# Re-banking the PSUM tiles of the source-ranking phase and shortening its pipeline lags to match

A Trainium2 kernel in raw Bass, reviewed for correctness before it was run.

## The reference

~~~python
import numpy as np
import jax
import jax.numpy as jnp
def _softmax(x, axis=-1):
    return jax.nn.softmax(x, axis=axis)
def _gelu(x):
    return jax.nn.gelu(x, approximate=True)
def _silu(x):
    return jax.nn.silu(x)
def _sigmoid(x):
    return jax.nn.sigmoid(x)
def _layernorm(x, axis=-1, eps=1e-05):
    m = jnp.mean(x, axis=axis, keepdims=True)
    v = jnp.var(x, axis=axis, keepdims=True)
    return (x - m) / jnp.sqrt(v + eps)
def _scatter_add(tgt, idx, src, axis=0):
    return tgt.at[idx].add(src)
def _segment_sum(src, seg, n):
    return jax.ops.segment_sum(src, seg, n)
kernel_name = 'mk_gnn_preln_d4_gnn_r32_5ce2f7'
def setup_inputs(seed: int=0):
    np.random.seed(seed)
    _w = jnp.asarray
    def _rec_inputs():
        import jax
        import jax.numpy as jnp
        _gk = jax.random.key(seed)
        x = -0.0006008 + 1.001 * jax.random.normal(jax.random.fold_in(_gk, 1), (50000, 256), jnp.float32)
        src = jax.random.randint(jax.random.fold_in(_gk, 2), (50000,), 0, 50000, jnp.int32)
        dst = jnp.minimum((50000 * jax.random.uniform(jax.random.fold_in(_gk, 3), (50000,)) ** 2.0).astype(jnp.int32), 49999)
        _o = jnp.argsort(dst, stable=True)
        src = src[_o]
        dst = dst[_o]
        edge_attr_2 = jax.random.uniform(jax.random.fold_in(_gk, 12), (50000, 2), jnp.float32, 0.0, 1)
        edge_weight = jax.random.uniform(jax.random.fold_in(_gk, 14), (50000,), jnp.float32, 0.0, 1)
        return (x, src, dst, edge_attr_2, edge_weight)
    x, src, dst, edge_attr_2, edge_weight = _rec_inputs()
    def _L0_gnn_setup():
        import jax, jax.numpy as jnp
        import numpy as np
        N_NODES = 10000
        N_EDGES = 10000
        D_IN = 256
        D_OUT = 256
        MAX_NORM = 0.95
        def _expmap0(u):
            un = jnp.linalg.norm(u, axis=-1, keepdims=True)
            un_c = jnp.maximum(un, 1e-15)
            return jnp.tanh(un_c) * u / un_c
        key = jax.random.key(seed)
        ks = jax.random.split(key, 7)
        x = jax.random.normal(ks[0], (N_NODES, D_IN), dtype=jnp.float32)
        edge_index = jax.random.randint(ks[1], (2, N_EDGES), 0, N_NODES, dtype=jnp.int64)
        W = jax.random.normal(ks[2], (D_OUT, D_IN), dtype=jnp.float32) * (1.0 / np.sqrt(D_IN))
        b = jax.random.normal(ks[3], (D_OUT,), dtype=jnp.float32) * 0.02
        mag_w = jax.random.normal(ks[4], (1, D_IN), dtype=jnp.float32) * 0.02
        mag_b = jax.random.normal(ks[5], (1,), dtype=jnp.float32) * 0.02
        attn_w = jax.random.normal(ks[6], (1, 2 * D_OUT), dtype=jnp.float32) * (1.0 / np.sqrt(2 * D_OUT))
        return {'x': x, 'edge_index': edge_index, 'W': W, 'b': b, 'mag_w': mag_w, 'mag_b': mag_b, 'attn_w': attn_w}
    _L0_gnn_all = _L0_gnn_setup()
    _L0_gnn_in = {k: v for k, v in _L0_gnn_all.items() if k in ('W', 'b', 'mag_w', 'mag_b', 'attn_w')}
    del _L0_gnn_all
    def _L1_gnn_setup():
        import jax, jax.numpy as jnp
        import numpy as np
        N_NODES = 3125
        N_EDGES = 100000
        D_IN = 256
        D_OUT = 256
        key = jax.random.key(seed)
        k1, k2, k3, k4, k5, k6 = jax.random.split(key, 6)
        x = jax.random.normal(k1, (N_NODES, D_IN), dtype=jnp.float32)
        edge_src = jax.random.randint(k2, (N_EDGES,), 0, N_NODES, dtype=jnp.int64)
        edge_dst = jax.random.randint(k3, (N_EDGES,), 0, N_NODES, dtype=jnp.int64)
        adj_vals = jax.random.uniform(k4, (N_EDGES,), dtype=jnp.float32)
        bound = 2.0 * np.sqrt(6.0 / (D_IN + D_OUT))
        w_nbr = jax.random.uniform(k5, (D_IN, D_OUT), dtype=jnp.float32, minval=-bound, maxval=bound)
        w_own = jax.random.uniform(k6, (D_IN, D_OUT), dtype=jnp.float32, minval=-bound, maxval=bound)
        bias = jnp.zeros((D_OUT,), dtype=jnp.float32)
        return {'x': x, 'edge_src': edge_src, 'edge_dst': edge_dst, 'adj_vals': adj_vals, 'w_nbr': w_nbr, 'w_own': w_own, 'bias': bias}
    _L1_gnn_all = _L1_gnn_setup()
    _L1_gnn_in = {k: v for k, v in _L1_gnn_all.items() if k in ('w_nbr', 'w_own', 'bias')}
    del _L1_gnn_all
    def _L2_gnn_setup():
        import jax, jax.numpy as jnp
        import numpy as np
        N_NODES = 10000
        N_EDGES = 10000
        D_IN = 256
        D_OUT = 256
        NEG_SLOPE = 0.2
        key = jax.random.key(seed)
        ks = jax.random.split(key, 8)
        feature = jax.random.normal(ks[0], (N_NODES, D_IN), dtype=jnp.float32)
        src = jax.random.randint(ks[1], (N_EDGES,), 0, N_NODES, dtype=jnp.int32)
        dst = jax.random.randint(ks[2], (N_EDGES,), 0, N_NODES, dtype=jnp.int32)
        s = 1.0 / np.sqrt(D_IN)
        W_s = jax.random.normal(ks[3], (D_OUT, D_IN), dtype=jnp.float32) * s
        W_t = jax.random.normal(ks[4], (D_OUT, D_IN), dtype=jnp.float32) * s
        W_attn = jax.random.normal(ks[5], (1, D_OUT), dtype=jnp.float32) * (1.0 / np.sqrt(D_OUT))
        W_fc = jax.random.normal(ks[6], (D_OUT, D_IN), dtype=jnp.float32) * s
        b_fc = jnp.zeros((D_OUT,), dtype=jnp.float32)
        return {'feature': feature, 'src': src, 'dst': dst, 'W_s': W_s, 'W_t': W_t, 'W_attn': W_attn, 'W_fc': W_fc, 'b_fc': b_fc}
    _L2_gnn_all = _L2_gnn_setup()
    _L2_gnn_in = {k: v for k, v in _L2_gnn_all.items() if k in ('W_s', 'W_t', 'W_attn', 'W_fc', 'b_fc')}
    del _L2_gnn_all
    def _L3_gnn_setup():
        import jax, jax.numpy as jnp
        import numpy as np
        N_NODES = 3125
        N_EDGES = 50000
        IN_FEATS = 256
        OUT_FEATS = 64
        NUM_HEADS = 4
        key = jax.random.key(seed)
        k_h, k_adj, k_dir, k_wf, k_wr, k_af = jax.random.split(key, 6)
        h = jax.random.normal(k_h, (N_NODES, IN_FEATS), dtype=jnp.float32)
        adj = jax.random.randint(k_adj, (2, N_EDGES), 0, N_NODES, dtype=jnp.int64)
        bit = jax.random.randint(k_dir, (N_EDGES,), 0, 2).astype(jnp.float32)
        direction = jnp.stack([bit, 1.0 - bit], axis=1)
        s_w = float(np.sqrt(6.0 / (IN_FEATS + OUT_FEATS)))
        s_a = float(np.sqrt(6.0 / (NUM_HEADS + OUT_FEATS)))
        W_forward = jax.random.uniform(k_wf, (OUT_FEATS, IN_FEATS), jnp.float32, -s_w, s_w)
        W_reverse = jax.random.uniform(k_wr, (OUT_FEATS, IN_FEATS), jnp.float32, -s_w, s_w)
        attn_forward = jax.random.uniform(k_af, (1, NUM_HEADS, OUT_FEATS), jnp.float32, -s_a, s_a)
        return {'h': h, 'adj': adj, 'direction': direction, 'W_forward': W_forward, 'W_reverse': W_reverse, 'attn_forward': attn_forward}
    _L3_gnn_all = _L3_gnn_setup()
    _L3_gnn_in = {k: v for k, v in _L3_gnn_all.items() if k in ('W_forward', 'W_reverse', 'attn_forward')}
    del _L3_gnn_all
    return {'x': x, 'src': src, 'dst': dst, 'edge_attr_2': edge_attr_2, 'edge_weight': edge_weight, 'L0_gnn_W': _L0_gnn_in['W'], 'L0_gnn_b': _L0_gnn_in['b'], 'L0_gnn_mag_w': _L0_gnn_in['mag_w'], 'L0_gnn_mag_b': _L0_gnn_in['mag_b'], 'L0_gnn_attn_w': _L0_gnn_in['attn_w'], 'L1_gnn_w_nbr': _L1_gnn_in['w_nbr'], 'L1_gnn_w_own': _L1_gnn_in['w_own'], 'L1_gnn_bias': _L1_gnn_in['bias'], 'L2_gnn_W_s': _L2_gnn_in['W_s'], 'L2_gnn_W_t': _L2_gnn_in['W_t'], 'L2_gnn_W_attn': _L2_gnn_in['W_attn'], 'L2_gnn_W_fc': _L2_gnn_in['W_fc'], 'L2_gnn_b_fc': _L2_gnn_in['b_fc'], 'L3_gnn_W_forward': _L3_gnn_in['W_forward'], 'L3_gnn_W_reverse': _L3_gnn_in['W_reverse'], 'L3_gnn_attn_forward': _L3_gnn_in['attn_forward']}
def reference(x, src, dst, edge_attr_2, edge_weight, L0_gnn_W, L0_gnn_b, L0_gnn_mag_w, L0_gnn_mag_b, L0_gnn_attn_w, L1_gnn_w_nbr, L1_gnn_w_own, L1_gnn_bias, L2_gnn_W_s, L2_gnn_W_t, L2_gnn_W_attn, L2_gnn_W_fc, L2_gnn_b_fc, L3_gnn_W_forward, L3_gnn_W_reverse, L3_gnn_attn_forward):
    import jax
    import jax.numpy as jnp
    def _L0_gnn_ref(x, edge_index, W, b, mag_w, mag_b, attn_w):
        import jax, jax.numpy as jnp
        import numpy as np
        N_NODES = 10000
        N_EDGES = 10000
        D_IN = 256
        D_OUT = 256
        MAX_NORM = 0.95
        def _expmap0(u):
            un = jnp.linalg.norm(u, axis=-1, keepdims=True)
            un_c = jnp.maximum(un, 1e-15)
            return jnp.tanh(un_c) * u / un_c
        N = x.shape[0]
        F_out = W.shape[0]
        h_raw = x @ W.T + b
        h_dir = h_raw / jnp.maximum(jnp.linalg.norm(h_raw, axis=-1, keepdims=True), 1e-12)
        h_mag = jax.nn.sigmoid(x @ mag_w.T + mag_b) * 1.5
        h = h_dir * h_mag
        src, tgt = (edge_index[0], edge_index[1])
        h_src = h[src]
        h_tgt = h[tgt]
        a_s, a_t = (attn_w[0, :F_out], attn_w[0, F_out:])
        scores = h_src @ a_s + h_tgt @ a_t
        mx = jnp.maximum(jax.ops.segment_max(scores, tgt, num_segments=N), -1000000000.0)
        ex = jnp.exp(scores - mx[tgt])
        se = jax.ops.segment_sum(ex, tgt, num_segments=N)
        attn_weights = ex / (se[tgt] + 1e-10)
        agg = jax.ops.segment_sum(h_src * attn_weights[:, None], tgt, num_segments=N)
        h_combined = h + agg
        h_poincare = _expmap0(h_combined)
        norms = jnp.linalg.norm(h_poincare, axis=1, keepdims=True)
        return jnp.where(norms > MAX_NORM, h_poincare * (MAX_NORM / (norms + 1e-08)), h_poincare)
    def _L1_gnn_ref(x, edge_src, edge_dst, adj_vals, w_nbr, w_own, bias):
        import jax, jax.numpy as jnp
        import numpy as np
        N_NODES = 3125
        N_EDGES = 100000
        D_IN = 256
        D_OUT = 256
        h = x @ w_nbr
        msgs = adj_vals[:, None] * h[edge_src]
        agg = jax.ops.segment_sum(msgs, edge_dst, num_segments=x.shape[0])
        return agg + x @ w_own + bias
    def _L2_gnn_ref(feature, src, dst, W_s, W_t, W_attn, W_fc, b_fc):
        import jax, jax.numpy as jnp
        import numpy as np
        N_NODES = 10000
        N_EDGES = 10000
        D_IN = 256
        D_OUT = 256
        NEG_SLOPE = 0.2
        n = feature.shape[0]
        proj_s = feature @ W_s.T
        proj_t = feature @ W_t.T
        z = proj_s[src] + proj_t[dst]
        z = jnp.where(z >= 0, z, NEG_SLOPE * z)
        e = (z @ W_attn.T)[:, 0]
        m = jax.ops.segment_max(e, src, num_segments=n)
        m = jnp.where(jnp.isfinite(m), m, 0.0)
        e_exp = jnp.exp(e - m[src])
        denom = jax.ops.segment_sum(e_exp, src, num_segments=n)
        alpha = e_exp / denom[src]
        msg = feature[src] * alpha[:, None]
        agg = jax.ops.segment_sum(msg, dst, num_segments=n)
        return agg @ W_fc.T + b_fc
    def _L3_gnn_ref(h, adj, direction, W_forward, W_reverse, attn_forward):
        import jax, jax.numpy as jnp
        import numpy as np
        N_NODES = 3125
        N_EDGES = 50000
        IN_FEATS = 256
        OUT_FEATS = 64
        NUM_HEADS = 4
        N = h.shape[0]
        H = attn_forward.shape[1]
        h_fwd = h @ W_forward.T
        h_rev = h @ W_reverse.T
        src, dst = (adj[0], adj[1])
        messages = h_fwd[src] * direction[:, 0:1] + h_rev[src] * direction[:, 1:2]
        scores = jnp.einsum('ef,hf->eh', messages, attn_forward[0])
        scores = jax.nn.leaky_relu(scores, negative_slope=0.2)
        exp_scores = jnp.exp(scores - scores.max(axis=0, keepdims=True))
        sum_exp = jax.ops.segment_sum(exp_scores, dst, num_segments=N)
        norm = exp_scores / (sum_exp[dst] + 1e-10)
        outs = [jax.ops.segment_sum(messages * norm[:, hd:hd + 1], dst, num_segments=N) for hd in range(H)]
        out = jnp.stack(outs, axis=1)
        return out.reshape(N, -1)
    edge_index = jnp.stack([src, dst])
    h = jnp.maximum(_layernorm(x, axis=-1), 0.0)
    x = x + _L0_gnn_ref(h, edge_index, L0_gnn_W, L0_gnn_b, L0_gnn_mag_w, L0_gnn_mag_b, L0_gnn_attn_w)
    h = jnp.maximum(_layernorm(x, axis=-1), 0.0)
    x = x + _L1_gnn_ref(h, src, dst, edge_weight, L1_gnn_w_nbr, L1_gnn_w_own, L1_gnn_bias)
    h = jnp.maximum(_layernorm(x, axis=-1), 0.0)
    x = x + _L2_gnn_ref(h, src, dst, L2_gnn_W_s, L2_gnn_W_t, L2_gnn_W_attn, L2_gnn_W_fc, L2_gnn_b_fc)
    h = jnp.maximum(_layernorm(x, axis=-1), 0.0)
    x = x + _L3_gnn_ref(h, edge_index, edge_attr_2, L3_gnn_W_forward, L3_gnn_W_reverse, L3_gnn_attn_forward)
    return x
_drawn_inputs = setup_inputs
def setup_inputs(seed=0):
    import zlib
    import numpy as np
    out = dict(_drawn_inputs(seed))
    spreads = {'L1_gnn_bias': (0.0, 0.1), 'L2_gnn_b_fc': (0.0, 0.1)}
    factors = {'L0_gnn_b': 44.899, 'L0_gnn_mag_w': 85.48, 'L0_gnn_attn_w': 200.0, 'L2_gnn_W_s': 63.496}
    for name, (base, spread) in spreads.items():
        noise = np.random.default_rng([zlib.crc32(name.encode()), seed]).standard_normal(out[name].shape)
        drawn = base * np.exp(spread * noise) if base else spread * noise
        out[name] = jnp.asarray(drawn.astype(out[name].dtype))
    for name, factor in factors.items():
        out[name] = (out[name] * factor).astype(out[name].dtype)
    return out
~~~

## The kernel before

This version failed with a data race:

~~~text
PsumBankConflict: PSUM bank conflict (core 0): Activation READ(rank_src_turn) and the earlier PE WRITE(rank_src_turn) both use PSUM bank 1, partitions 0-31, and nothing orders them: the earlier instruction is PE instruction #2071 and engine Activation is only synchronized with PE instructions through #2070. Two engines may not access one 2048-byte PSUM bank within the same 32-partition quadrant at the same time, reads included and whether or not their bytes overlap (here partitions 0-127 on PE and 0-127 on Activation): the bank is one single-ported RAM per partition and the hardware does not arbitrate. On trn2 the NEFF runs to completion and NRT reports TRAINIUM_NC_ERROR_TYPE_PSUM_COLLISION (NRT_EXEC_COMPLETED_WITH_ERR, code 1004), a colliding read can return corrupted data and a colliding Activation or DVE write is mostly dropped; measured for every pairing of a PE write, an Activation read or write and a DVE read or write in one block, clean across quadrants and across banks. Order the two with a semaphore wait, or put them on different banks. (neuron-cc's scheduler fences such pairs, in a pass concourse does not run; Tile serializes the accesses to each PSUM bank.)
[cut]
~~~

Parts that the change does not touch are left out, as marked.

~~~python
from contextlib import ExitStack
import concourse.bass as bass
from concourse import mybir
ALU = mybir.AluOpType
ACT = mybir.ActivationFunctionType
AX = mybir.AxisListType
F32 = mybir.dt.float32
BF16 = mybir.dt.bfloat16
I32 = mybir.dt.int32
P = 128
U = 8
R = 16
BANKS = 8
D = 256
FAR = 1e30
class Phase:
    def __init__(self, nc, name):
        self.nc, self.name, self.sems, self.ctx = nc, name, [], ExitStack()
    def sb(self, name, shape, dt=F32):
        return self.ctx.enter_context(self.nc.sbuf_tensor(f"{self.name}_{name}", shape, dt))
    def ps(self, name, shape, dt=F32):
        return self.ctx.enter_context(self.nc.psum_tensor(f"{self.name}_{name}", shape, dt))
    def sem(self, name):
        self.sems.append(self.nc.alloc_semaphore(f"{self.name}_{name}"))
# ... lines 25 to 67 left out
def load_edges(nc, k, a, rows):
    ph = Phase(nc, "load")
    E, TC, B = k.E, k.TC, k.TC // P
# ... lines 71 to 96 left out
    with nc.Block() as block:
# ... lines 98 to 103 left out
        def _(sp):
# ... lines 105 to 110 left out
            for at_rows, b, lo, hi in before_runs():
                sp.dma_start(prev_i[at_rows, b:b + 1],
                             a["dst"][(lo - 1) * P:(hi - 1) * P].rearrange("(n w) -> n w", w=P)[:, P - 1:P],
                             allow_slow_non_contiguous=True).then_inc(landed, 16)
            sp.wait_ge(rows_made, 5)
            for b in range(B):
# ... lines 117 to 121 left out
        def _(dve):
# ... lines 123 to 140 left out
            for n in range(5):
                dve.wait_ge(turn, n + 1)
                nc.vector.tensor_copy(k.fields[:, :, n], turned[n][:]).then_inc(s_done, 1)
        @block.tensor
        def _(pe):
            pe.wait_ge(cast, 4)
            pe.wait_ge(landed, n_landed)
            for n, t in enumerate([raw[0], raw[1], raw[2], part[0], part[1]]):
                for b in range(B):
                    ins = nc.tensor.transpose(turned[n][:, b * P:(b + 1) * P], t[:, b, :], k.ident[:])
                ins.then_inc(turn, 1)
            pe.wait_ge(step, 4)
            nc.tensor.matmul(p_falls[0:1, 0:1], most[:], k.ones[:, 0:1], start=True, stop=True).then_inc(summed, 1)
    ph.close()
def rank_phase(nc, k, name, key, payload, width, target, only_if):
    ph = Phase(nc, name)
    NI, NT, NTH = k.NT // U, k.NT, k.NT
# ... lines 158 to 172 left out
    p_rank = [ph.ps(f"rank{n}", [P, 512]) for n in range(2)]
    p_add = [ph.ps(f"add{n}", [P, 512]) for n in range(2)]
    digits, hist_hot, hist_mm = ph.sem("digits"), ph.sem("hist_hot"), ph.sem("hist_mm")
    prefix, prefix_mm, low_hot, high_hot = ph.sem("prefix"), ph.sem("prefix_mm"), ph.sem("low_hot"), ph.sem("high_hot")
    turned, copied, same, masked = ph.sem("turned"), ph.sem("copied"), ph.sem("same"), ph.sem("masked")
    ranked, added, advanced, picked_n = ph.sem("ranked"), ph.sem("added"), ph.sem("advanced"), ph.sem("picked_n")
    index_ready, row_ready, turn_pool = ph.sem("index_ready"), ph.sem("row_ready"), ph.sem("turn_pool")
    stored = ph.sem_per_slot("stored")
    def engaged(engine):
        return engine.If(engine.value_load(only_if[0:1, 0:1], min_val=0, max_val=1) > 0)
    def hots(i, j, first, which, sem_low, sem_high, mm):
        t = i * U + j
        nc.vector.tensor_scalar(at_low[j][:], k.ramp[:, 0:P], columns(low, t), None, ALU.is_equal).then_inc(sem_low, 1)
        nc.vector.tensor_scalar(at_high[j][:], k.ramp[:, 0:NTH], columns(high, t), None, ALU.is_equal).then_inc(sem_high, 1)
    with nc.Block() as block:
        @block.vector
        def _(dve):
            with engaged(dve):
# ... lines 191 to 206 left out
                dve.wait_ge(prefix_mm, 1)
                chain(nc.vector.tensor_copy(below[:], p_rank[0][:, 0:NTH]))
                chain(nc.vector.tensor_tensor_scan(upto[:], p_rank[1][:, 0:NTH], zeros[:], 0.0, ALU.add, ALU.add))
                chain(nc.vector.tensor_tensor(below[:], below[:], upto[:], ALU.add))
                chain(nc.vector.tensor_tensor(starts[0][:], below[:], p_rank[1][:, 0:NTH], ALU.subtract))
                dve.sem_inc(prefix, 1)
                def tiles(i, first):
                    for j in range(U):
                        t = i * U + j
                        if not first:
                            dve.wait_ge(ranked, t - U + 1)
                            dve.wait_ge(added, t - U + 1)
                            dve.wait_ge(picked_n, t - U + 1)
                        hots(i, j, first, 0, low_hot, high_hot, None)
                    for j in range(U):
                        t = i * U + j
                        dve.wait_ge(same, t + 1)
                        if not first or j >= 2:
                            dve.wait_ge(ranked, t - 1)
                        nc.vector.tensor_tensor(earlier[j % 2][:], p_same[j % 2][:, 0:P], k.before[:], ALU.mult).then_inc(masked, 1)
                        dve.wait_ge(added, t + 1)
                        if not first or j >= 1:
# ... lines 229 to 234 left out
                        if not first or j >= 2:
                            dve.wait_ge(picked_n, t - 1)
                        if not first:
                            dve.wait_ge(index_ready, t - U + 1)
                        nc.vector.tensor_tensor_reduce(picked[j % 2][:], at_high[j][:], p_rank[j % 2][:, 0:NTH], 1.0, 0.0,
                                                       ALU.mult, ALU.add, rank_f[:, j:j + 1]).then_inc(picked_n, 1)
                        dve.wait_ge(picked_n, t + 1)
                        if not first:
                            dve.wait_ge(stored[j], i * 16)
# ... lines 244 to 246 left out
        def _(pe):
            with engaged(pe):
                def histogram(i, first):
                    for j in range(U):
                        pe.wait_ge(hist_hot, (i * U + j + 1) * 2)
                        nc.tensor.matmul(p_count, at_low[j][:], at_high[j][:], start=first and j == 0, stop=False,
                                         skip_group_check=True).then_inc(hist_mm, 1)
                peeled(pe, NI, histogram)
                pe.wait_ge(digits, 7)
                nc.tensor.matmul(p_rank[0][:, 0:NTH], k.before[:], counts[:], start=True, stop=True)
                nc.tensor.matmul(p_rank[1][:, 0:NTH], k.ones[:], counts[:], start=True, stop=True).then_inc(prefix_mm, 1)
                def tiles(i, first):
                    def head(j):
                        t = i * U + j
                        pe.wait_ge(low_hot, t + 1)
                        if not first or j >= 2:
                            pe.wait_ge(copied, 2 * (t - 1))
                        nc.tensor.transpose(p_turn[j % 2][:, 0:P], at_low[j][:], k.ident_bf[:]).then_inc(turned, 1)
                    head(0)
                    for j in range(U):
                        t = i * U + j
                        if j + 1 < U:
                            head(j + 1)
                        pe.wait_ge(copied, 2 * (t + 1))
                        if not first or j >= 2:
                            pe.wait_ge(masked, t - 1)
                        nc.tensor.matmul(p_same[j % 2][:, 0:P], low_tb[j % 2][:], low_tb[j % 2][:], start=True,
                                         stop=True).then_inc(same, 1)
                        pe.wait_ge(high_hot, t + 1)
                        if first and j == 0:
                            pe.wait_ge(prefix, 1)
                        if not first or j >= 2:
                            pe.wait_ge(advanced, t - 1)
                        nc.tensor.matmul(p_add[j % 2][:, 0:NTH], at_low[j][:], at_high[j][:], start=True,
                                         stop=True).then_inc(added, 1)
                        if not first or j >= 2:
                            pe.wait_ge(picked_n, t - 1)
                        if not first or j >= 1:
                            pe.wait_ge(advanced, t)
                        nc.tensor.matmul(p_rank[j % 2][:, 0:NTH], low_t[j % 2][:], starts[j % 2][:], start=True, stop=False)
                        pe.wait_ge(masked, t + 1)
                        nc.tensor.matmul(p_rank[j % 2][:, 0:NTH], earlier[j % 2][:], at_high[j][:], start=False,
                                         stop=True).then_inc(ranked, 1)
                peeled(pe, NI, tiles)
        @block.scalar
        def _(act):
            with engaged(act):
                def tiles(i, first):
                    for j in range(U):
                        t = i * U + j
                        act.wait_ge(turned, t + 1)
                        if not first or j >= 2:
                            act.wait_ge(ranked, t - 1)
                            act.wait_ge(same, t - 1)
                        nc.scalar.copy(low_tb[j % 2][:], p_turn[j % 2][:, 0:P]).then_inc(copied, 1)
                        nc.scalar.copy(low_t[j % 2][:], p_turn[j % 2][:, 0:P]).then_inc(copied, 1)
                        if not first:
                            act.wait_ge(stored[j], i * 16)
                        nc.scalar.copy(row[:, j, :], payload(t)).then_inc(row_ready, 1)
                peeled(act, NI, tiles)
        @block.gpsimd
        def _(pool):
            with engaged(pool):
                def tiles(i, first):
                    for j in range(U):
                        t = i * U + j
                        pool.wait_ge(index_ready, t + 1)
                        pool.sem_inc(turn_pool, 1)
                        pool.wait_ge(row_ready, t + 1)
                        pool.sem_inc(turn_pool, 1)
                        nc.gpsimd.indirect_dma_start(target, bass.IndirectOffsetOnAxis(rank_i[:, j:j + 1], 0), row[:, j, :],
                                                     None, bounds_check=k.NP - 1, oob_is_err=False).then_inc(stored[j], 16)
                peeled(pool, NI, tiles)
                for j in range(U):
                    pool.wait_ge(stored[j], NI * 16)
    ph.close()
def rank_sources(nc, k, pos_out, ends, score):
    ph = Phase(nc, "rank_src")
    NT, NTH, BLOCKS, FOUR, TWO = k.NT, k.NT, k.NT // U, 4, 2 * U
    key_i, part_i = ph.sb("key_i", [P, k.TC], I32), ph.sb("part_i", [P, k.TC], I32)
    high, low = ph.sb("high", [P, k.TC]), ph.sb("low", [P, k.TC])
    at_low = ph.sb("at_low", [P, NT, P], BF16)
    at_high = [ph.sb(f"at_high{n}", [P, NTH], BF16) for n in range(U)]
    low_t = [ph.sb(f"low_t{n}", [P, P]) for n in range(U)]
    low_tb = [ph.sb(f"low_tb{n}", [P, P], BF16) for n in range(FOUR)]
    earlier = [ph.sb(f"earlier{n}", [P, P], BF16) for n in range(FOUR)]
    starts = [ph.sb(f"starts{n}", [P, NTH]) for n in range(FOUR)]
    counts, below, upto, zeros = (ph.sb(n, [P, NTH]) for n in ("counts", "below", "upto", "zeros"))
    picked = [ph.sb(f"picked{n}", [P, NTH], BF16) for n in range(2)]
    rank_f = ph.sb("rank_f", [P, U])
    take_src, take_dst = ph.sb("take_src", [P, TWO], I32), ph.sb("take_dst", [P, TWO], I32)
    of_src, of_dst = ph.sb("of_src", [P, TWO, 2]), ph.sb("of_dst", [P, TWO, 2])
    p_run, p_turn, p_same = ph.ps("run", [P, 512]), ph.ps("turn", [P, 1024], BF16), ph.ps("same", [P, 512])
    p_rank = [ph.ps(f"rank{n}", [P, 512]) for n in range(FOUR)]
    digits, hist_low, hist_high, hist_mm = ph.sem("digits"), ph.sem("hist_low"), ph.sem("hist_high"), ph.sem("hist_mm")
    prefix, prefix_mm, high_hot = ph.sem("prefix"), ph.sem("prefix_mm"), ph.sem("high_hot")
    turned, copied_b, copied, same, masked = (ph.sem(n) for n in ("turned", "copied_b", "copied", "same", "masked"))
    ranked, added, snapped, picked_n, rank_kept = (ph.sem(n) for n in ("ranked", "added", "snapped", "picked_n", "rank_kept"))
    indexed, scored, turn_pool = ph.sem("indexed"), ph.sem("scored"), ph.sem("turn_pool")
    got = ph.sem_per_slot("got", 2)
    def after(engine, sem, count):
        if not isinstance(count, int) or count > 0:
            engine.wait_ge(sem, count)
    def walk(engine, stages):
        deepest = max(lag for lag, _ in stages)
        def tile(i, j):
            for lag, stage in stages:
                t = i * U + j - lag
                if isinstance(t, int) and not 0 <= t < NT:
                    continue
                stage(t, (j - lag) % U)
        for c in range(2 * U):
            tile(c // U, c % U)
        with engine.Fori(2, BLOCKS) as i:
            for j in range(U):
                tile(i, j)
        for j in range(deepest):
            tile(BLOCKS, j)
    with nc.Block() as block:
        @block.vector
        def _(dve):
            chain = Chain(dve, digits)
            chain(nc.vector.memset(zeros[:], 0.0))
            chain(nc.vector.tensor_copy(key_i[:], k.fields[:, :, 0]))
            chain(nc.vector.tensor_scalar(part_i[:], key_i[:], 7, None, ALU.logical_shift_right))
            chain(nc.vector.tensor_copy(high[:], part_i[:]))
            chain(nc.vector.tensor_scalar(part_i[:], key_i[:], P - 1, None, ALU.bitwise_and))
            chain(nc.vector.tensor_copy(low[:], part_i[:]))
            def hot_low(t, j):
                nc.vector.tensor_scalar(at_low[:, bass.ds(t, 1), :].rearrange("p o f -> p (o f)"), k.ramp[:, 0:P],
                                        columns(low, t), None, ALU.is_equal).then_inc(hist_low, 1)
            def hot_high(t, j, done):
                nc.vector.tensor_scalar(at_high[j][:], k.ramp[:, 0:NTH], columns(high, t), None, ALU.is_equal).then_inc(done, 1)
            def histogram(t, j):
                hot_low(t, j)
                after(dve, hist_mm, t - U + 1)
                hot_high(t, j, hist_high)
            walk(dve, [(0, histogram)])
            dve.wait_ge(hist_mm, NT)
            chain(nc.vector.tensor_copy(counts[:], p_run[:, 0:NTH]))
            dve.wait_ge(prefix_mm, 1)
            chain(nc.vector.tensor_copy(below[:], p_rank[0][:, 0:NTH]))
            chain(nc.vector.tensor_tensor_scan(upto[:], p_rank[1][:, 0:NTH], zeros[:], 0.0, ALU.add, ALU.add))
            chain(nc.vector.tensor_tensor(below[:], below[:], upto[:], ALU.add))
            chain(nc.vector.tensor_tensor(p_run[:, 0:NTH], below[:], p_rank[1][:, 0:NTH], ALU.subtract))
            dve.sem_inc(prefix, 1)
            def head(t, j):
                after(dve, ranked, t - U + 1)
                after(dve, added, t - U + 1)
                after(dve, picked_n, t - U + 1)
                hot_high(t, j, high_hot)
            def before_in_tile(t, j):
                dve.wait_ge(same, t + 1)
                after(dve, ranked, t - FOUR + 1)
                nc.vector.tensor_tensor(earlier[j % FOUR][:], p_same[:, (j % FOUR) * P:(j % FOUR + 1) * P], k.before[:],
                                        ALU.mult).then_inc(masked, 1)
            def pick(t, j):
                dve.wait_ge(ranked, t + 1)
                dve.wait_ge(high_hot, t + 1)
                after(dve, picked_n, t - 1)
                if j == 0 and not (isinstance(t, int) and t < U):
                    dve.wait_ge(rank_kept, t // U if isinstance(t, int) else (t >> 3))
                nc.vector.tensor_tensor_reduce(picked[j % 2][:], at_high[j][:], p_rank[j % FOUR][:, 0:NTH], 1.0, 0.0,
                                               ALU.mult, ALU.add, rank_f[:, j:j + 1]).then_inc(picked_n, 1)
                if j == U - 1:
                    dve.wait_ge(picked_n, t + 1)
                    nc.vector.tensor_copy(columns(pos_out, t - U + 1, U), rank_f[:]).then_inc(rank_kept, 1)
            walk(dve, [(0, head), (3, before_in_tile), (7, pick)])
        @block.tensor
        def _(pe):
            def histogram(t, j):
                pe.wait_ge(hist_low, t + 1)
                pe.wait_ge(hist_high, t + 1)
                nc.tensor.matmul(p_run[:, 0:NTH], at_low[:, bass.ds(t, 1), :].rearrange("p o f -> p (o f)"), at_high[j][:],
                                 start=isinstance(t, int) and t == 0, stop=False, skip_group_check=True).then_inc(hist_mm, 1)
            walk(pe, [(0, histogram)])
            pe.wait_ge(digits, 7)
            nc.tensor.matmul(p_rank[0][:, 0:NTH], k.before[:], counts[:], start=True, stop=True)
            nc.tensor.matmul(p_rank[1][:, 0:NTH], k.ones[:], counts[:], start=True, stop=True).then_inc(prefix_mm, 1)
            pe.wait_ge(prefix, 1)
            def add(t, j):
                pe.wait_ge(high_hot, t + 1)
                pe.wait_ge(snapped, t + 1)
                nc.tensor.matmul(p_run[:, 0:NTH], at_low[:, bass.ds(t, 1), :].rearrange("p o f -> p (o f)"), at_high[j][:],
                                 start=False, stop=False, skip_group_check=True).then_inc(added, 1)
            def turn(t, j):
                after(pe, copied, t - FOUR + 1)
                nc.tensor.transpose(p_turn[:, (j % FOUR) * P:(j % FOUR + 1) * P],
                                    at_low[:, bass.ds(t, 1), :].rearrange("p o f -> p (o f)"), k.ident_bf[:]).then_inc(turned, 1)
            def match(t, j):
                pe.wait_ge(copied_b, t + 1)
                after(pe, masked, t - FOUR + 1)
                nc.tensor.matmul(p_same[:, (j % FOUR) * P:(j % FOUR + 1) * P], low_tb[j % FOUR][:], low_tb[j % FOUR][:],
                                 start=True, stop=True, skip_group_check=True).then_inc(same, 1)
            def rank(t, j):
                pe.wait_ge(copied, t + 1)
                pe.wait_ge(snapped, t + 1)
                after(pe, picked_n, t - FOUR + 1)
                nc.tensor.matmul(p_rank[j % FOUR][:, 0:NTH], low_t[j][:], starts[j % FOUR][:], start=True, stop=False)
                pe.wait_ge(masked, t + 1)
                pe.wait_ge(high_hot, t + 1)
                nc.tensor.matmul(p_rank[j % FOUR][:, 0:NTH], earlier[j % FOUR][:], at_high[j][:], start=False,
                                 stop=True).then_inc(ranked, 1)
            walk(pe, [(2, add), (0, turn), (1, match), (5, rank)])
        @block.scalar
        def _(act):
            act.wait_ge(prefix, 1)
            def snap(t, j):
                after(act, added, t)
                after(act, ranked, t - FOUR + 1)
                nc.scalar.copy(starts[j % FOUR][:], p_run[:, 0:NTH]).then_inc(snapped, 1)
            def copies(t, j):
                act.wait_ge(turned, t + 1)
                after(act, same, t - FOUR + 1)
                nc.scalar.copy(low_tb[j % FOUR][:], p_turn[:, (j % FOUR) * P:(j % FOUR + 1) * P]).then_inc(copied_b, 1)
                after(act, ranked, t - U + 1)
                nc.scalar.copy(low_t[j][:], p_turn[:, (j % FOUR) * P:(j % FOUR + 1) * P]).then_inc(copied, 1)
            walk(act, [(2, snap), (0, copies)])
        @block.gpsimd
        def _(pool):
            def block_of(i, half, uses):
                at = half * U
                nc.gpsimd.tensor_copy(take_src[:, at:at + U], columns(k.src_i, i * U, U)).then_inc(indexed, 1)
                nc.gpsimd.tensor_copy(take_dst[:, at:at + U], columns(k.dst_i, i * U, U)).then_inc(indexed, 1)
                pool.wait_ge(indexed, 2 * (i + 1))
                pool.sem_inc(turn_pool, 1)
                for j in range(at, at + U):
                    nc.gpsimd.indirect_dma_start(of_src[:, j, :], None, ends,
                                                 bass.IndirectOffsetOnAxis(take_src[:, j:j + 1], 0)).then_inc(got[half], 16)
                    nc.gpsimd.indirect_dma_start(of_dst[:, j, :], None, ends,
                                                 bass.IndirectOffsetOnAxis(take_dst[:, j:j + 1], 0)).then_inc(got[half], 16)
            def join(i, half, uses):
                at = half * U
                pool.wait_ge(got[half], 16 * 2 * U * uses)
                nc.gpsimd.tensor_tensor(columns(score, i * U, U), of_src[:, at:at + U, 0], of_dst[:, at:at + U, 1],
                                        ALU.add).then_inc(scored, 1)
                pool.wait_ge(scored, i + 1)
                pool.sem_inc(turn_pool, 1)
            block_of(0, 0, 1)
            block_of(1, 1, 1)
            join(0, 0, 1)
            with pool.Fori(1, BLOCKS // 2) as i:
                block_of(2 * i, 0, i + 1)
                join(2 * i - 1, 1, i)
                block_of(2 * i + 1, 1, i + 1)
                join(2 * i, 0, i + 1)
            if BLOCKS % 2:
                block_of(BLOCKS - 1, 0, BLOCKS // 2 + 1)
            join(2 * (BLOCKS // 2) - 1, 1, BLOCKS // 2)
            if BLOCKS % 2:
                join(BLOCKS - 1, 0, BLOCKS // 2 + 1)
    ph.close()
def segments(nc, k, name, keys, rows, width, same_prev, same_next, whole, field=0):
    ph = Phase(nc, name)
    B = whole.shape[1]
    fields = keys.shape[1]
    got = ph.sb("got", [P, B, width, fields])
    key = got[:, :, :, field]
    prev, nxt = ph.sb("prev", [P, B]), ph.sb("next", [P, B])
    preset, landed, s_done = ph.sem("preset"), ph.sem("landed"), ph.sem("done")
    table = keys.rearrange("(r w) c -> r w c", w=width)
    n_dma = 0
# ... lines 509 to 511 left out
    with nc.Block() as block:
        @block.sync
        def _(sp):
            sp.wait_ge(preset, 3)
            for b in range(B):
# ... lines 517 to 520 left out
                if n > a:
                    sp.dma_start(prev[a:n, b:b + 1], table[r + a - 1:r + n - 1, width - 1, field:field + 1],
                                 allow_slow_non_contiguous=True).then_inc(landed, 16)
                m = min(n, rows - r - 1)
                if m > 0:
                    sp.dma_start(nxt[0:m, b:b + 1], table[r + 1:r + 1 + m, 0, field:field + 1],
                                 allow_slow_non_contiguous=True).then_inc(landed, 16)
        @block.vector
        def _(dve):
# ... lines 530 to 541 left out
def segment_reduce(nc, k, name, val, same_prev, same_next, whole, op, out):
    ph = Phase(nc, name)
    B, W = whole.shape[1], val.shape[2]
# ... lines 545 to 553 left out
    carry = ph.sb("carry", [P, 2, B])
    p_rows = [ph.ps(f"rows{n}", [P, 512]) for n in range(6)]
    p_carry = ph.ps("p_carry", [P, 512])
    step_done, ends_out, rows_in = ph.sem("step"), ph.sem("ends_out"), ph.sem("rows_in")
    F, L = slice(0, W), W - 1
# ... lines 559 to 612 left out
def sorted_edges(nc, k, sorted_rows, dst_keys):
    ph = Phase(nc, "sorted")
    B, NT = k.TC // P, k.NT
    got = ph.sb("got", [P, B, P, 5])
    field = [{1: k.dst_row, 2: k.weight_row}[n] if n in (1, 2) else ph.sb(f"field{n}", [P, B, P]) for n in range(5)]
    turned = [ph.ps(f"turned{n}", [P, B * P]) for n in range(5)]
    preset, landed, split, turn, s_done, kept = (ph.sem(n) for n in ("preset", "landed", "split", "turn", "done", "kept"))
    with nc.Block() as block:
        @block.sync
# ... lines 622 to 634 left out
        def _(dve):
# ... lines 636 to 639 left out
            for n in range(5):
                dve.wait_ge(turn, n + 1)
                nc.vector.tensor_copy(k.fields[:, :, n], turned[n][:]).then_inc(s_done, 1)
        @block.tensor
        def _(pe):
            for n in range(5):
                pe.wait_ge(split, n + 1)
                for b in range(B):
                    ins = nc.tensor.transpose(turned[n][:, b * P:(b + 1) * P], field[n][:, b, :], k.ident[:])
                ins.then_inc(turn, 1)
    ph.close()
def edge_columns(nc, k):
# ... lines 652 to 660 left out
G = 4
ROWS = G * P
class Steps(Chain):
    def __init__(self, engine, sem, turn, each):
        self.engine, self.sem, self.base, self.n, self.each = engine, sem, turn * each, 0, each
    def __call__(self, instruction):
# ... lines 667 to 676 left out
GATHER_LAG = 2
S = 4
# ... lines 679 to 688 left out
def pipeline(engine, groups, stages, apart=0):
# ... lines 690 to 692 left out
    def step(i, c):
        for lag, stage in stages:
            side = (c - lag) % S
            uses = i + (c - lag - side) // S
            H = uses * S + side
# ... lines 698 to 710 left out
def plan(nc, k, dst_row, tables):
    ph = Phase(nc, "plan")
    NT, B, K = k.NT, k.TC // P, k.K
    HALF = (K + 1) // 2
# ... lines 715 to 732 left out
    with nc.Block() as block:
# ... lines 734 to 738 left out
        def _(sp):
            sp.dma_start(ends[:], k.dst_keys.rearrange("(o n w) -> o n w", o=1, w=P)[:, :, P - 1],
                         allow_slow_non_contiguous=True).then_inc(landed, 16)
            sp.wait_ge(kept, 1)
            for table, rows in zip(tables, (places[:].rearrange("o n c -> o (n c)"), needs[:].rearrange("o n c -> o (n c)"),
# ... lines 744 to 822 left out
def by_step(nc, k, name, rows, out):
    ph = Phase(nc, name)
    B, HALF = k.TC // P, (k.K + 1) // 2
# ... lines 826 to 852 left out
def merge(nc, k, name, base, out, table=None, weight=None, heads=None):
    ph = Phase(nc, name)
    NT, K, NI, LAG = k.NT, k.K, k.NT // U, 4
# ... lines 856 to 862 left out
    T = S
# ... lines 864 to 881 left out
    with nc.Block() as block:
# ... lines 883 to 897 left out
        def _(dve):
            def go(i, first, n):
                for j in range(n):
# ... lines 901 to 905 left out
                    else:
                        ins = nc.vector.tensor_scalar(mask[j][:], k.ramp[:, 0:P], columns(k.dst_at, s), columns(weight, s),
                                                      ALU.is_equal, ALU.mult)
                    ins.then_inc(masked, 1)
            in_steps(dve, go)
        @block.tensor
        def _(pe):
# ... lines 913 to 916 left out
            def go(i, first, n):
                at = addresses(pe, places, i * (2 * U), 2 * n)
                for j in range(n):
                    s = i * U + j
                    pe.wait_ge(masked, s + 1)
                    pe.wait_ge(clear, s + 1)
                    nc.tensor.matmul(banks[:, bass.ds(nc.s_assert_within(
                        at[2 * j + 1], 0, (BANKS - 1) * 512, skip_runtime_bounds_check_because=small), D)], mask[j][:], rows[:, bass.ds(at[2 * j], D)],
                                     start=False, stop=False, skip_group_check=True).then_inc(steps, 1)
            in_steps(pe, go)
        @block.scalar
        def _(act):
# ... lines 929 to 933 left out
            def seed(q, g):
                if g == 0:
                    act.wait_ge(held_got[q.h], 16 * (q.i + 1))
                nc.scalar.copy(bank(q, g), held[q.h][:, g, :]).then_inc(seeded, 1)
            at = []
            def flush(q):
# ... lines 940 to 943 left out
                for g in range(G):
                    act.wait_ge(steps, at[q.h * G + g])
                    if g == 0 and not q.new:
                        act.wait_ge(put[q.h], 16 * q.i)
                    nc.scalar.copy(total[q.h][:, g, :], bank(q, g)).then_inc(kept, 1)
                    if seeds:
                        act.wait_ge(kept, G * q.H + g + 1)
# ... lines 951 to 1021 left out
def shares_by_edge(nc, k, shares, out):
    ph = Phase(nc, "share_in")
    NI = k.NT // U
    HALF = U // 2
# ... lines 1026 to 1028 left out
    with nc.Block() as block:
        @block.gpsimd
        def _(pool):
            def tiles(i, first):
                for j in range(U):
                    t = i * U + j
                    if j % HALF == 0:
                        if not first:
                            pool.wait_ge(copied, 2 * i - 1 + j // HALF)
                            pool.sem_inc(turn_pool, 1)
                        nc.gpsimd.tensor_copy(take_i[:, j:j + HALF], columns(k.pos_i, t, HALF)).then_inc(indexed, 1)
# ... lines 1040 to 1045 left out
        def _(dve):
            def tiles(i, first):
                for j in range(U):
                    dve.wait_ge(got_in[j], 16 * (i + 1))
                    if j % HALF == HALF - 1:
                        nc.vector.tensor_copy(columns(out, i * U + j - HALF + 1, HALF), got[:, j - HALF + 1:j + 1]).then_inc(copied, 1)
            peeled(dve, NI, tiles)
    ph.close()
def node_pass(nc, k, layer, x_in, mixed_in=None, tables=()):
# ... lines 1055 to 1095 left out
    with nc.Block() as block:
# ... lines 1097 to 1259 left out
        def _(pe):
            def turn(q, g):
                t = G * q.H + g
                pe.wait_ge(normed, q.H + 1)
# ... lines 1264 to 1291 left out
        def _(act):
# ... lines 1293 to 1304 left out
            def rectify(q, g):
                t = G * q.H + g
                act.wait_ge(turned, t + 1)
                if not q.first:
                    act.wait_ge(product, t - G + 1)
                nc.scalar.activation(h_t[g][:], p_turn[g % 2][:, 0:D], ACT.Relu).then_inc(rectified, 1)
            def work(q):
                if q.first:
                    rectify(q, 0)
                for g in range(G):
# ... lines 1315 to 1324 left out
                    if layer == 2:
                        nc.scalar.copy(out[q.h][:, 0:2, g, :], p_out[0][g % banks][:].rearrange("p (n f) -> p n f", n=2))
                        nc.scalar.copy(out[q.h][:, 2, g, :], p_out[1][g % banks][:, 0:D]).then_inc(out_made, 1)
                    else:
                        width = D if layer == 1 else n_out
                        nc.scalar.copy(out[q.h][:, 0, g, :], p_out[0][g % banks][:, 0:width]).then_inc(out_made, 1)
            def measure(q):
                for g in range(G):
# ... lines 1333 to 1354 left out
def score_pass(nc, k, name, layer, table_src, table_dst=None, out=None, put=None, messages=None):
    ph = Phase(nc, name)
    NI, LAG = k.NT // U, 4
    W = {2: D, 3: 136}[layer]
# ... lines 1359 to 1366 left out
    with nc.Block() as block:
        @block.scalar
        def _(act):
            def index(t, j, late):
                if late is not None:
                    act.wait_ge(got_a[j], 16 * late)
                    if b is not None:
                        act.wait_ge(got_b[j], 16 * late)
                nc.scalar.copy(take_a[:, j:j + 1], columns(k.src_i, t)).then_inc(indexed, 1)
                if b is not None:
                    nc.scalar.copy(take_b[:, j:j + 1], columns(k.dst_i, t)).then_inc(indexed, 1)
            for j in range(LAG):
                index(j, j, None)
# ... lines 1380 to 1388 left out
        def _(pool):
            def store(t, j):
                pool.wait_ge(scored, t + 1)
                pool.sem_inc(turn_pool, 1)
                nc.gpsimd.indirect_dma_start(put, bass.IndirectOffsetOnAxis(pos_i[:, j:j + 1], 0), score[:, j, :],
                                             None, bounds_check=k.NP - 1, oob_is_err=False).then_inc(put_s[j], 16)
            def tiles(i, first):
                for j in range(U):
# ... lines 1397 to 1487 left out
def shares_by_source(nc, k, scores, shares):
    hold = Phase(nc, "by_src")
    W = k.NT
# ... lines 1491 to 1535 left out
def head_powers(nc, k, scores):
    ph = Phase(nc, "head_pow")
    NT = k.NT
# ... lines 1539 to 1566 left out
def head_shares(nc, k, powers):
    hold = Phase(nc, "heads")
    B, NT = k.TC // P, k.NT
# ... lines 1570 to 1619 left out
def weights(nc, k, a):
# ... lines 1621 to 1646 left out
    with nc.Block() as block:
        @block.sync
        def _(sp):
            for to, frm in loads + thin:
                sp.dma_start(to, frm, allow_slow_non_contiguous=True).then_inc(landed, 16)
        @block.tensor
        def _(pe):
# ... lines 1654 to 1675 left out
        def _(dve):
# ... lines 1677 to 1682 left out
            for n in range(4):
                nc.vector.tensor_copy(to[n], p_turn[n][:].rearrange("p (c o) -> p c o", c=2)).then_inc(s_done, 1)
            nc.vector.tensor_copy(k.w3[:, :, 0:P], p_flat[:, 0:2 * P].rearrange("p (c o) -> p c o", c=2)).then_inc(s_done, 1)
            nc.vector.tensor_copy(k.w0[:, :, D + 1:D + 3], p_attn[:, 0:4].rearrange("p (c o) -> p c o", c=2)).then_inc(s_done, 1)
# ... lines 1687 to 1691 left out
def gnn_kernel(nc, a, out, check=None):
# ... lines 1693 to 1697 left out
    B = k.TC // P
    assert k.N == k.E and k.N % G == 0
    def dram(name, shape):
        return nc.dram_tensor(name, shape, F32).ap()
    with ExitStack() as ctx:
        def sb(name, shape, dt=F32):
            return ctx.enter_context(nc.sbuf_tensor(name, shape, dt))
# ... lines 1705 to 1715 left out
        def early(name, shape, dt=F32):
            return until_heads.enter_context(nc.sbuf_tensor(name, shape, dt))
# ... lines 1718 to 1725 left out
        k.plan = [nc.dram_tensor(n, (1, w), I32).ap() for n, w in
# ... lines 1727 to 1793 left out
_INS = ["x", "src", "dst", "edge_attr_2", "edge_weight", "L0_gnn_W", "L0_gnn_b", "L0_gnn_mag_w", "L0_gnn_mag_b",
        "L0_gnn_attn_w", "L1_gnn_w_nbr", "L1_gnn_w_own", "L1_gnn_bias", "L2_gnn_W_s", "L2_gnn_W_t", "L2_gnn_W_attn",
        "L2_gnn_W_fc", "L2_gnn_b_fc", "L3_gnn_W_forward", "L3_gnn_W_reverse", "L3_gnn_attn_forward"]
def kernel(**inputs):
# ... lines 1798 to 1802 left out
    for name in _INS:
        array = np.ascontiguousarray(inputs[name])
        arrays[f"in_{name}"] = array
        aps[name] = nc.dram_tensor(f"in_{name}", array.shape, mybir.dt.from_np(array.dtype), kind="ExternalInput").ap()
    out = nc.dram_tensor("out_0", arrays["in_x"].shape, F32, kind="ExternalOutput").ap()
# ... lines 1808 to 1811 left out
~~~

## The change

The source-ranking phase computes, for each edge, its position in a stable counting sort by source. It is a software pipeline over PE, Activation and DVE, with gathers running on GpSimd. The change gives the transposes, same-bin matches and rank sums two PSUM tiles each, one bank per tile, alternating by tile parity, so that PE can fill one bank while another engine reads the other. The guarding waits are tightened from a depth of four to a depth of two, and the stage lags shrink so that the shallower pipeline still flows.

~~~diff
--- before.py
+++ after.py
@@ -335,10 +335,12 @@
     picked = [ph.sb(f"picked{n}", [P, NTH], BF16) for n in range(2)]
     rank_f = ph.sb("rank_f", [P, U])
     take_src, take_dst = ph.sb("take_src", [P, TWO], I32), ph.sb("take_dst", [P, TWO], I32)
     of_src, of_dst = ph.sb("of_src", [P, TWO, 2]), ph.sb("of_dst", [P, TWO, 2])
-    p_run, p_turn, p_same = ph.ps("run", [P, 512]), ph.ps("turn", [P, 1024], BF16), ph.ps("same", [P, 512])
-    p_rank = [ph.ps(f"rank{n}", [P, 512]) for n in range(FOUR)]
+    p_run = ph.ps("run", [P, 512])
+    p_turn = [ph.ps(f"turn{n}", [P, 1024], BF16) for n in range(2)]
+    p_same = [ph.ps(f"same{n}", [P, 512]) for n in range(2)]
+    p_rank = [ph.ps(f"rank{n}", [P, 512]) for n in range(2)]
     digits, hist_low, hist_high, hist_mm = ph.sem("digits"), ph.sem("hist_low"), ph.sem("hist_high"), ph.sem("hist_mm")
     prefix, prefix_mm, high_hot = ph.sem("prefix"), ph.sem("prefix_mm"), ph.sem("high_hot")
     turned, copied_b, copied, same, masked = (ph.sem(n) for n in ("turned", "copied_b", "copied", "same", "masked"))
     ranked, added, snapped, picked_n, rank_kept = (ph.sem(n) for n in ("ranked", "added", "snapped", "picked_n", "rank_kept"))
@@ -397,22 +399,22 @@
                 hot_high(t, j, high_hot)
             def before_in_tile(t, j):
                 dve.wait_ge(same, t + 1)
                 after(dve, ranked, t - FOUR + 1)
-                nc.vector.tensor_tensor(earlier[j % FOUR][:], p_same[:, (j % FOUR) * P:(j % FOUR + 1) * P], k.before[:],
+                nc.vector.tensor_tensor(earlier[j % FOUR][:], p_same[j % 2][:, 0:P], k.before[:],
                                         ALU.mult).then_inc(masked, 1)
             def pick(t, j):
                 dve.wait_ge(ranked, t + 1)
                 dve.wait_ge(high_hot, t + 1)
                 after(dve, picked_n, t - 1)
                 if j == 0 and not (isinstance(t, int) and t < U):
                     dve.wait_ge(rank_kept, t // U if isinstance(t, int) else (t >> 3))
-                nc.vector.tensor_tensor_reduce(picked[j % 2][:], at_high[j][:], p_rank[j % FOUR][:, 0:NTH], 1.0, 0.0,
+                nc.vector.tensor_tensor_reduce(picked[j % 2][:], at_high[j][:], p_rank[j % 2][:, 0:NTH], 1.0, 0.0,
                                                ALU.mult, ALU.add, rank_f[:, j:j + 1]).then_inc(picked_n, 1)
                 if j == U - 1:
                     dve.wait_ge(picked_n, t + 1)
                     nc.vector.tensor_copy(columns(pos_out, t - U + 1, U), rank_f[:]).then_inc(rank_kept, 1)
-            walk(dve, [(0, head), (3, before_in_tile), (7, pick)])
+            walk(dve, [(0, head), (2, before_in_tile), (4, pick)])
         @block.tensor
         def _(pe):
             def histogram(t, j):
                 pe.wait_ge(hist_low, t + 1)
@@ -429,26 +431,26 @@
                 pe.wait_ge(snapped, t + 1)
                 nc.tensor.matmul(p_run[:, 0:NTH], at_low[:, bass.ds(t, 1), :].rearrange("p o f -> p (o f)"), at_high[j][:],
                                  start=False, stop=False, skip_group_check=True).then_inc(added, 1)
             def turn(t, j):
-                after(pe, copied, t - FOUR + 1)
-                nc.tensor.transpose(p_turn[:, (j % FOUR) * P:(j % FOUR + 1) * P],
+                after(pe, copied, t - 1)
+                nc.tensor.transpose(p_turn[j % 2][:, 0:P],
                                     at_low[:, bass.ds(t, 1), :].rearrange("p o f -> p (o f)"), k.ident_bf[:]).then_inc(turned, 1)
             def match(t, j):
                 pe.wait_ge(copied_b, t + 1)
-                after(pe, masked, t - FOUR + 1)
-                nc.tensor.matmul(p_same[:, (j % FOUR) * P:(j % FOUR + 1) * P], low_tb[j % FOUR][:], low_tb[j % FOUR][:],
+                after(pe, masked, t - 1)
+                nc.tensor.matmul(p_same[j % 2][:, 0:P], low_tb[j % FOUR][:], low_tb[j % FOUR][:],
                                  start=True, stop=True, skip_group_check=True).then_inc(same, 1)
             def rank(t, j):
                 pe.wait_ge(copied, t + 1)
                 pe.wait_ge(snapped, t + 1)
-                after(pe, picked_n, t - FOUR + 1)
-                nc.tensor.matmul(p_rank[j % FOUR][:, 0:NTH], low_t[j][:], starts[j % FOUR][:], start=True, stop=False)
+                after(pe, picked_n, t - 1)
+                nc.tensor.matmul(p_rank[j % 2][:, 0:NTH], low_t[j][:], starts[j % FOUR][:], start=True, stop=False)
                 pe.wait_ge(masked, t + 1)
                 pe.wait_ge(high_hot, t + 1)
-                nc.tensor.matmul(p_rank[j % FOUR][:, 0:NTH], earlier[j % FOUR][:], at_high[j][:], start=False,
+                nc.tensor.matmul(p_rank[j % 2][:, 0:NTH], earlier[j % FOUR][:], at_high[j][:], start=False,
                                  stop=True).then_inc(ranked, 1)
-            walk(pe, [(2, add), (0, turn), (1, match), (5, rank)])
+            walk(pe, [(2, add), (0, turn), (1, match), (3, rank)])
         @block.scalar
         def _(act):
             act.wait_ge(prefix, 1)
             def snap(t, j):
@@ -457,11 +459,11 @@
                 nc.scalar.copy(starts[j % FOUR][:], p_run[:, 0:NTH]).then_inc(snapped, 1)
             def copies(t, j):
                 act.wait_ge(turned, t + 1)
                 after(act, same, t - FOUR + 1)
-                nc.scalar.copy(low_tb[j % FOUR][:], p_turn[:, (j % FOUR) * P:(j % FOUR + 1) * P]).then_inc(copied_b, 1)
+                nc.scalar.copy(low_tb[j % FOUR][:], p_turn[j % 2][:, 0:P]).then_inc(copied_b, 1)
                 after(act, ranked, t - U + 1)
-                nc.scalar.copy(low_t[j][:], p_turn[:, (j % FOUR) * P:(j % FOUR + 1) * P]).then_inc(copied, 1)
+                nc.scalar.copy(low_t[j][:], p_turn[j % 2][:, 0:P]).then_inc(copied, 1)
             walk(act, [(2, snap), (0, copies)])
         @block.gpsimd
         def _(pool):
             def block_of(i, half, uses):
~~~

## The check

The check is the build for the chip, then a run in the instruction-level simulator with its race detector on. The run must end, and the outputs must be finite and agree with the reference within bounds. The ways it can end:

A. it passes
B. a data race: two accesses to the same memory (SBUF, PSUM or DRAM) that nothing orders, a PSUM bank conflict among them
C. a semaphore race: a wait that different increments can meet, or an increment or clear that is not ordered with a wait and can change what the wait sees
D. deadlock or hang: instructions wait on each other for ever, whether the build finds the cycle, the simulator stops, or the run times out
E. NaN or inf turns up in an output or on the way
F. wrong values: finite, but they differ from the reference by more than the check allows
G. a read of memory that was never written or still holds another tile's data, or an access out of bounds
H. the build refuses the kernel: no space, an operand or instruction that the hardware rules do not allow, or a check of the builder such as low-precision accumulation
I. the chip stops the program with an error

## The review, before the run

**PSUM space.** `p_run` takes 1 bank. `p_turn` takes 2, since `[P, 1024]` BF16 is 2048 bytes. `p_same` and `p_rank` take 2 each. That is 7 of 8 banks, one tile per bank.

Below, t is a tile. A wait for n on a per-tile semaphore means tiles 0..n-1 are done.

**`p_turn[t%2]`** (the earlier failure).
- PE writes it after `after(pe, copied, t - 1)`, so copies(t-2) has finished. `copied` sits on the second of the two ACT reads, and ACT is in order, so both are covered.
- ACT reads after `turned >= t+1`. The unordered turn(t+1) goes to the other bank. Safe.

**`p_same[t%2]`.** PE waits `masked >= t-1`, so DVE has read tile t-2. DVE waits `same >= t+1`. Safe.

**`p_rank[t%2]`.**
- PE waits `picked_n >= t-1`, so pick(t-2) is done. DVE waits `ranked >= t+1`, which is on the second matmul of the group.
- The first use follows the prefix reads of `p_rank[0]` and `p_rank[1]`, which `pe.wait_ge(prefix, 1)` covers.

**`p_run`.** This is one bank shared by three engines.
- DVE's write ends before `prefix`, and PE and ACT both wait on it.
- snap(t) waits `added >= t`, and add(t) waits `snapped >= t+1`, so the two strictly alternate.
- The histogram set the written bits on columns 0:NTH. No later `start=True` touches this bank, so the adds accumulate onto DVE's seed. This is the rule in the Trainium skill's PSUM page.

**SBUF rings.**
- `starts`, `earlier` and `low_tb` have 4 slots. They are reused after `ranked >= t-3`, `ranked >= t-3` and `same >= t-3`, so tile t-4 is finished.
- `low_t` and `at_high` have 8 slots and wait for t-7 counts. `at_high` waits on all three of `ranked`, `added` and `picked_n`.
- `picked` has 2 slots, guarded by `picked_n >= t-1`.

**Deadlock, at PE step c.**
- add(c-2) needs snap(c-2), at ACT step c. That needs add(c-3) and copies(c-1), and copies(c-1) needs turn(c-1). Both PE stages belong to step c-1.
- turn(c) needs copies(c-2).
- match(c-1) needs copies(c-1), and also before_in_tile(c-3) at DVE step c-1. The latter needs match(c-3), at PE step c-2.
- rank(c-3) needs pick(c-5) at DVE step c-1, which needs rank(c-5) at PE step c-2. It also needs masked tile c-3, available as above.
- DVE steps up to c-1 need nothing later than PE step c-2, and head needs only tile c-9 or older.
- Every edge goes to an earlier PE step, so there is no cycle. From an empty pipe, turn(0), copies(0), match(0), snap(0) and add(0) proceed.

**Trips and tails.** `walk` unrolls 16 steps, loops from 2 to BLOCKS, then drains 4, 3 and 2 steps on DVE, PE and ACT.
- pick's last drained tile is NT-4+3 = NT-1. rank's is NT-3+2 = NT-1. snap and add end on NT-1.
- Slot indices use `(j - lag) % U`, which agrees with t modulo 8, so parity agrees too.
- With lag 4, the slot-0 pick falls at j=4 with t = 8i, so `t >> 3` is i, which matches `rank_kept`.
- The slot-7 pick falls at j=3 with t = 8i-1, so the stored columns start at 8i-8. All are in range.

**GpSimd.** It is unchanged. Each half has 16 gathers per use and waits for 256 per use, with no later gather of that half issued yet. `indexed` and `scored` follow block order, odd BLOCKS included.

**Numerics.** The algebra is unchanged: the start for the bin, plus the earlier matches in the tile. `starts` and `low_t` are F32. `picked` is BF16, but the sum lands in F32 `rank_f`. If the reduction summed the rounded products, ranks above 256 would break. That line was present before, and the engine computes in fp32.

**Least trust.** The code after the previous stopping point deserves the least trust. Most of this phase's pipeline and the phases behind it were not vouched for by the last run, and parts of them are not shown. The visible parts give each concurrent stage its own bank, for example `p_out[0][g % banks]`.

Chances: A 0.77, B 0.07, C 0.02, D 0.04, E 0.01, F 0.05, G 0.02, H 0.01, I 0.01.

Forecast: A.

## The result

The version passed the check. It also gave the right result on a Trainium2 chip.

## Why

**The reported pair.** The earlier run stopped on `Activation READ(rank_src_turn)` against `PE WRITE(rank_src_turn)` in one bank. There `p_turn` was a single `[P, 1024]` BF16 tile, 2048 bytes, cut into four column slots. The wait `after(pe, copied, t - FOUR + 1)` kept slots apart, not the bank, so PE could write one tile's columns while Activation read another's.

Now `p_turn` is two tiles, one bank each. PE waits `after(pe, copied, t - 1)`, so copies(t-2) is finished before turn(t) writes the same bank. Activation waits `act.wait_ge(turned, t + 1)`. The one transpose that these two waits let run beside the reads of tile t is tile t+1, in the other bank.

Two slips would have weakened this guard. With `t - FOUR + 1` and two banks, the wait no longer covers the reads of tile t-2. Waiting on `copied_b` instead of `copied` covers only the first of Activation's two reads. At these lags a second order would still have held: from step 2 on, PE issues add(t-2) before turn(t), add(t-2) waits for snap(t-2), and snap(t-2) follows copies(t-1) in Activation's order. The start-up steps have no add, which is where turn(1) could meet the reads of tile 0.

**`p_same`.** It had the same four-slots-in-one-bank shape, read by DVE. Whether it would have been reported next was not run. Now `after(pe, masked, t - 1)` and `dve.wait_ge(same, t + 1)` order each bank both ways.

**`p_rank`.** It falls from four banks to two, which pays for the others: 1 + 2 + 2 + 2 is 7, as 1 + 1 + 1 + 4 was before. `after(pe, picked_n, t - 1)` protects the older reader. `ranked` sits on the second matmul of each pair, so pick never reads a half sum. The prefix reads of both tiles end before `pe.wait_ge(prefix, 1)`.

**`p_run`.** DVE seeds it and PE adds to it with `start=False`. The histogram's first matmul has `start` set and writes columns 0:NTH on all 128 partitions; every later one writes the same region. The written bits stay set through the DVE write, so the adds accumulate. Snap and add alternate through `after(act, added, t)` and `pe.wait_ge(snapped, t + 1)`. Placing a `start=True` group in that bank after the histogram would have cleared the bits, and the next add would have overwritten the running starts.

**The lags.** With a two-deep guard, rank(t), at PE step t+3, needs pick(t-2). With lag 4 that is DVE step t+2. By then DVE has needed match no later than tile t, which is at PE step t+1. Every wait points to an earlier PE step.

A mixed edit would have hung. Take rank at lag 3 and `before_in_tile` at lag 2, with pick left at lag 7. In PE's order rank(2), at step 5, comes before match(5), at step 6. In DVE's order `before_in_tile` for tile 5 comes just before pick(0), both at step 7. PE would wait at rank(2) for pick(0), while DVE waited for match(5). By the same count, all the old lags together with the new waits close no such cycle. Neither variant was run.

**Tails.** DVE drains 4 steps, PE 3 and Activation 2, so pick, rank, add and snap all end on tile NT-1. Slots come from `(j - lag) % U`; U is even, so bank parity follows the tile number.

**Not settled.** The earlier run stopped at its first conflict, so it says nothing about what came after. The pass covers the paths that the run executed but does not test each wait separately, nor show which have slack. `Chain`, `columns` and `Phase.close` are left out above; the runs vouch for them, not the code shown.

## On a chip

A simulator pass leaves open whether real timing and real PSUM state behave as modelled; here the chip also gave the right result, though that samples only the timings that occurred. According to the Trainium skill's PSUM page the hardware neither arbitrates nor stalls a bank collision, so safety rests on the waits in the code rather than on that run.

## The review in hindsight

The forecast was right. The deciding step was the treatment of `p_turn`: "`copied` sits on the second of the two ACT reads, and ACT is in order, so both are covered", together with "The unordered turn(t+1) goes to the other bank". That answers the reported conflict by bank instead of by column. The step-by-step ordering of PE, Activation and DVE then closed the risk that the tighter waits brought in, a deadlock.

One statement was weaker than it looked: "The visible parts give each concurrent stage its own bank, for example `p_out[0][g % banks]`". The value of `banks` and the waits around that line are left out, so the line proves nothing about ordering in that phase. The pass settled it, not the argument. The doubt about BF16 `picked` was rightly left as a remark: only the bank index on that line changed, and the right result fits a sum taken in fp32.

## What to carry to other kernels

Guard PSUM by bank and quadrant, not by column slot: several slots in one bank give PE no room to write while another engine reads, however deep the semaphore allows. When a ring is moved to separate banks with fewer slots, change every reuse wait to the new depth and attach it to the last reader of the tile. Then walk each engine's program order step by step, since a shallower guard with an unchanged lag on one engine can close a cycle. For an accumulator that DVE seeds with anything but zero, check that an earlier matmul has left the written bits set on every column that will be added to, and that no later `start=True` matmul and no later PE transpose lands in that bank.
